# A change to a kernel

A Trainium2 kernel in raw Bass. Each change is traced through the code before it is run; then its result is given, and at the end why.

## The inputs

From the reference program:

~~~python
kernel_name = 'mk_decoder_postln_d2_seqx_r4_c7c674'
~~~

The reference program's inputs, by name, type and shape:

~~~text
x: float32 [2, 1024, 256]
ctx_1024: float32 [2, 64, 256]
mask_1x1xSxS2_fk1: float32 [1, 1, 1024, 64]
L0_attn_Wq: float32 [256, 256]
L0_attn_bq: float32 [256]
L0_attn_Wk: float32 [256, 256]
L0_attn_bk: float32 [256]
L0_attn_Wv: float32 [256, 256]
L0_attn_bv: float32 [256]
L0_attn_Wo: float32 [256, 256]
L0_attn_bo: float32 [256]
L0_xattn_wq_w: float32 [256, 256]
L0_xattn_wk_w: float32 [256, 256]
L0_xattn_wv_w: float32 [256, 256]
L0_xattn_dense_w: float32 [256, 256]
L0_xattn_wq_b: float32 [256]
L0_xattn_wk_b: float32 [256]
L0_xattn_wv_b: float32 [256]
L0_xattn_dense_b: float32 [256]
L0_ffn_weight: float32 [256, 256]
L0_ffn_bias: float32 [256]
L0_ffn_delta_w: float32 [256, 8]
L0_ffn_delta_act: float32 [1]
L1_attn_Wq: float32 [256, 1024]
L1_attn_bq: float32 [1024]
L1_attn_Wk: float32 [256, 256]
L1_attn_bk: float32 [256]
L1_attn_Wv: float32 [256, 256]
L1_attn_bv: float32 [256]
L1_attn_Wo: float32 [1024, 256]
L1_attn_bo: float32 [256]
L1_xattn_Wk: float32 [256, 256]
L1_xattn_bk: float32 [256]
L1_xattn_Wv: float32 [256, 256]
L1_xattn_bv: float32 [256]
L1_xattn_Wo: float32 [256, 256]
L1_xattn_bo: float32 [256]
L1_ffn_ln_gamma: float32 [256]
L1_ffn_ln_beta: float32 [256]
L1_ffn_router_w: float32 [8, 256]
L1_ffn_gate_up_w: float32 [8, 1024, 256]
L1_ffn_down_w: float32 [8, 256, 512]
~~~

## The kernel

This version passes the check below. Parts that the changes do not touch are left out, as marked.

~~~python
from contextlib import ExitStack, contextmanager
import numpy as np
import concourse.bass as bass
from concourse import mybir
F32 = mybir.dt.float32
F32R = mybir.dt.float32r
BF16 = mybir.dt.bfloat16
I32 = mybir.dt.int32
U32 = mybir.dt.uint32
ALU = mybir.AluOpType
ACT = mybir.ActivationFunctionType
AX = mybir.AxisListType
P = 128
BATCH, SEQ, D = 2, 1024, 256
# ... lines 15 to 18 left out
BANK = 512
WIDE = 2 * BANK
CHUNK = 64
GROUPS = WIDE // CHUNK
CTX = 64
HEADS = 16
DEPTH = D // HEADS
HALF_HEADS = HEADS // KD
NQ, NKV, HD = 16, 4, 64
# ... lines 28 to 35 left out
def need(engine, sem, count):
    if isinstance(count, int) and count <= 0:
        return
    engine.wait_ge(sem, count)
def apart(engine, waits_done):
    engine.sem_inc(waits_done, 1)
class Chain:
    def __init__(self, engine, sem, turn, steps):
        self.engine, self.sem, self.base, self.steps, self.n = engine, sem, turn * steps, steps, 0
    def __call__(self, instruction):
        self.n += 1
        instruction.then_inc(self.sem, 1)
        self.engine.wait_ge(self.sem, self.base + self.n)
    def end(self):
        assert self.n == self.steps, self.n
def lagged(engine, count, depth, step, turns=False):
    looped = (count - depth - 1) // UNROLL * UNROLL
    first = count - looped
    def take(t, turn, here):
        tiles = [t - lag if here(lag) else None for lag in range(depth + 1)]
        step(*tiles, turn % UNROLL) if turns else step(*tiles)
# ... lines 57 to 65 left out
        self.nc, self.ctx, self.dram, self.out = nc, ctx, dram, out
# ... lines 67 to 81 left out
    def sb(self, ctx, name, shape, dtype=F32):
        return ctx.enter_context(self.nc.sbuf_tensor(name, shape, dtype))
# ... lines 84 to 100 left out
class Tail:
    VARIANCE_STEPS = 2
    def __init__(self, core, ctx):
        self.core = core
# ... lines 105 to 108 left out
        self.rstd = core.sb(ctx, "tail_rstd", [P, 1])
        self.y_ready, self.y_read = core.sem("tail_y_ready"), core.sem("tail_y_read")
        self.resid_ready = core.sem("tail_resid_ready")
        self.var_ready, self.rstd_ready = core.sem("tail_var_ready"), core.sem("tail_rstd_ready")
        self.xn_ready, self.xn_stored = core.sem("tail_xn_ready"), core.sem("tail_xn_stored")
        self.xt_ready, self.xt_copied = core.sem("tail_xt_ready"), core.sem("tail_xt_copied")
        self.step = core.sem("tail_step")
        self.y = core.ps_y[:, 0:D]
        self.base = -TILES
    def begin(self, bias_row, xt_bank, last=False):
        self.bias_row, self.last = bias_row, last
        self.xt = xt_bank[:, D:2 * D].rearrange("p (k t) -> p k t", k=KD)
        self.base += TILES
    def pool_residual(self, pool, u):
        nc = self.core.nc
        nc.gpsimd.tensor_tensor(self.resid[:], self.core.x_nat[:, u, :], self.bias_row, ALU.add).then_inc(self.resid_ready, 1)
    def pool_rstd(self, pool, u):
        nc = self.core.nc
        pool.wait_ge(self.var_ready, self.base + u + 1)
        nc.gpsimd.tensor_tensor(self.rstd[:], self.var_eps[:], self.core.neg_half[:], ALU.pow).then_inc(self.rstd_ready, 1)
    def pool_store(self, pool, u):
        nc = self.core.nc
        pool.wait_ge(self.xn_ready, self.base + u + 1)
        apart(pool, self.core.pool_waited)
        nc.gpsimd.tensor_copy(self.core.x_nat[:, u, :], self.xn[:]).then_inc(self.xn_stored, 1)
    def dve_variance(self, dve, u):
        nc = self.core.nc
        link = Chain(dve, self.step, self.base + u, self.VARIANCE_STEPS)
        dve.wait_ge(self.y_ready, self.base + u + 1)
        dve.wait_ge(self.resid_ready, self.base + u + 1)
        need(dve, self.xn_ready, self.base + u)
        nc.vector.tensor_tensor(self.z[:], self.y, self.resid[:], ALU.add).then_inc(self.y_read, 1)
        dve.wait_ge(self.y_read, self.base + u + 1)
        link(nc.vector.bn_stats(self.stats[:], self.z[:]))
        apart(dve, self.core.dve_waited)
        link(nc.vector.bn_aggr(self.mv[:], self.stats[:]))
        nc.vector.tensor_scalar_add(self.var_eps[:], self.mv[:, 1:2], LN_EPS).then_inc(self.var_ready, 1)
        link.end()
    def dve_normalise(self, dve, u):
        nc = self.core.nc
        dve.wait_ge(self.rstd_ready, self.base + u + 1)
        if not self.last:
            need(dve, self.xt_ready, self.base + u)
        need(dve, self.xn_stored, self.base + u)
        nc.vector.tensor_scalar(self.xn[:], self.z[:], self.mv[:, 0:1], self.rstd[:, 0:1],
                                ALU.subtract, ALU.mult).then_inc(self.xn_ready, 1)
    def pe_output_free(self, pe, u):
        need(pe, self.y_read, self.base + u)
    def pe_transpose(self, pe, u):
        nc = self.core.nc
        pe.wait_ge(self.xn_ready, self.base + u + 1)
        need(pe, self.xt_copied, self.base + u)
        for k in range(KD):
            last = nc.tensor.transpose(self.xt[:, k, :], self.xn[:, k * P:(k + 1) * P], self.core.ident[:])
        last.then_inc(self.xt_ready, 1)
    def act_store_transposed(self, act, u):
        nc = self.core.nc
        act.wait_ge(self.xt_ready, self.base + u + 1)
        nc.scalar.copy(self.core.x_tr[:, :, bass.ds(u * P, P)], self.xt).then_inc(self.xt_copied, 1)
def stage_constants(core):
    nc = core.nc
    with nc.Block() as block:
        @block.gpsimd
        def _(pool):
            nc.gpsimd.memset(core.neg_half[:], -0.5).then_inc(core.consts_ready, 1)
            nc.gpsimd.memset(core.ident[:], 0.0).then_inc(core.ident_step, 1)
            pool.wait_ge(core.ident_step, 1)
            nc.gpsimd.affine_select(out=core.ident[:], in_=core.ident[:], compare_op=ALU.not_equal, fill=1.0, base=0,
                                    pattern=[[-1, P]], channel_multiplier=1).then_inc(core.consts_ready, 1)
            pool.wait_ge(core.consts_ready, 2)
def stage_chunk_attention(core, mx, prefetch):
    nc, dram = core.nc, core.dram
    x_tr = core.x_tr
    with core.stage() as ctx:
        wq, wk, wv, wo = (core.sb(ctx, f"ca_w{c}", [P, KD, D]) for c in "qkvo")
        bq, bk, bv = (core.sb(ctx, f"ca_b{c}", [P, KD]) for c in "qkv")
        bo_row = core.sb(ctx, "ca_bo", [P, D])
        k_tr = core.sb(ctx, "ca_k_tr", [P, KD, N])
        v_tr = core.sb(ctx, "ca_v_tr", [P, KD, N])
        vw = core.sb(ctx, "ca_vw", [P, TILES, D])
# ... lines 189 to 195 stand in the diff
        diag = core.sb(ctx, "ca_diag", [P, P])
        diag_tr = core.sb(ctx, "ca_diag_tr", [P, P])
        mx.begin(ctx)
        tail = core.tail
        tail.begin(bo_row[:], core.ps_ct)
        LAGS = 5
        loaded, proj_ready = core.sem("ca_loaded"), core.sem("ca_proj_ready")
        proj_copied = core.sem("ca_proj_copied")
        q_ready, q_copied = core.sem("ca_q_ready"), core.sem("ca_q_copied")
        s_ready, top_ready, e_ready = core.sem("ca_s_ready"), core.sem("ca_top_ready"), core.sem("ca_e_ready")
        recip_ready, probs_ready = core.sem("ca_recip_ready"), core.sem("ca_probs_ready")
        diag_ready, diag_tr_ready = core.sem("ca_diag_ready"), core.sem("ca_diag_tr_ready")
        diag_tr_copied, diag_zeroed = core.sem("ca_diag_tr_copied"), core.sem("ca_diag_zeroed")
        first_step, second_step = core.sem("ca_first_step"), core.sem("ca_second_step")
        wk_loaded, x_tr_loaded = core.sem("ca_wk_loaded"), [core.sem(f"ca_x_tr_loaded{n}") for n in range(N // BANK)]
        LOADS = 6
        SCALE = float(D) ** -0.5
        ps_scores = [core.ps_s, core.ps_e]
        banks = [core.ps_s[:, 0:BANK], core.ps_s[:, BANK:WIDE], core.ps_e[:, 0:BANK], core.ps_e[:, BANK:WIDE]]
        pieces = [(w, b, dst, h, n) for w, b, dst in ((wk, bk, k_tr), (wv, bv, v_tr)) for h in range(KD)
                  for n in range(N // BANK)]
        n_pieces = len(pieces) + TILES
        def bank_free(engine, g):
            need(engine, proj_copied, g - 3)
        with nc.Block() as block:
            @block.sync
            def _(sp):
                sp.dma_start(wk[:], dram["ca_wk"].rearrange("(k p) n -> p k n", p=P)).then_inc(wk_loaded, 16)
                sp.dma_start(bk[:], dram["ca_bk"]).then_inc(wk_loaded, 16)
                for n in range(N // BANK):
                    tokens = slice(n * BANK, (n + 1) * BANK)
                    sp.dma_start(x_tr[:, :, tokens], dram["x_tr"].rearrange("(k p) t -> p k t", p=P)[:, :, tokens]).then_inc(x_tr_loaded[n], 16)
                for dst, name in ((wv, "ca_wv"), (wo, "ca_wo"), (wq, "ca_wq")):
                    sp.dma_start(dst[:], dram[name].rearrange("(k p) n -> p k n", p=P)).then_inc(loaded, 16)
                for dst, name in ((bv, "ca_bv"), (bq, "ca_bq"), (bo_row, "ca_bo_row")):
                    sp.dma_start(dst[:], dram[name]).then_inc(loaded, 16)
                mx.load(sp)
                sp.dma_start(core.x_nat[:], dram["x"].rearrange("(n p) d -> p n d", p=P)).then_inc(core.x_loaded, 16)
                for weights in prefetch:
                    weights.load(sp)
            @block.tensor
            def _(pe):
                pe.wait_ge(wk_loaded, 16 * 2)
                for g, (w, _, _, h, n) in enumerate(pieces):
                    if g < N // BANK:
                        pe.wait_ge(x_tr_loaded[n], 16)
                    if g == len(pieces) // 2:
                        pe.wait_ge(loaded, 16 * LOADS)
                    bank_free(pe, g)
                    for k in range(KD):
                        last = nc.tensor.matmul(banks[g % 4], w[:, k, h * P:(h + 1) * P], x_tr[:, k, n * BANK:(n + 1) * BANK],
                                                start=(k == 0), stop=(k == KD - 1))
                    last.then_inc(proj_ready, 1)
                pe.wait_ge(proj_copied, len(pieces))
                for t in range(TILES):
                    g = len(pieces) + t
                    bank_free(pe, g)
                    for k in range(KD):
                        last = nc.tensor.matmul(banks[g % 4][:, 0:D], v_tr[:, k, t * P:(t + 1) * P], wo[:, k, :],
                                                start=(k == 0), stop=(k == KD - 1))
                    last.then_inc(proj_ready, 1)
                pe.wait_ge(proj_copied, n_pieces)
                mx.pe_transpose(pe)
                pe.wait_ge(mx.parts_ready, mx.PARTS + 1)
                def step(t, u1, u2, u3, u4, u5, turn):
                    if u1 is not None:
                        ps = ps_scores[(turn - 1) % 2]
                        pe.wait_ge(q_copied, u1 + 1)
                        need(pe, e_ready, u1 - 1)
                        for n in range(SEQ // BANK):
                            for k in range(KD):
                                last = nc.tensor.matmul(
                                    ps[:, n * BANK:(n + 1) * BANK], q_tr[:, k, :],
                                    k_tr[:, k, bass.ds((u1 // SEQ_TILES) * SEQ + n * BANK, BANK)],
                                    start=(k == 0), stop=(k == KD - 1))
                        last.then_inc(s_ready, 1)
                    if u5 is not None:
                        if u3 is not None:
                            pe.wait_ge(diag_tr_copied, u3)
                        tail.pe_transpose(pe, u5)
                    if u3 is not None:
                        pe.wait_ge(diag_ready, u3 + 1)
                        need(pe, diag_tr_copied, u3)
                        nc.tensor.transpose(core.ps_ct[:, 0:P], diag[:], core.ident[:]).then_inc(diag_tr_ready, 1)
                    if t is not None:
                        need(pe, q_copied, t)
                        for h in range(KD):
                            for k in range(KD):
                                last = nc.tensor.matmul(core.ps_q[:, h * P:(h + 1) * P], wq[:, k, h * P:(h + 1) * P],
                                                        x_tr[:, k, bass.ds(t * P, P)], start=(k == 0), stop=(k == KD - 1))
                        last.then_inc(q_ready, 1)
                    if u3 is not None:
                        pe.wait_ge(diag_tr_copied, u3 + 1)
                        tail.pe_output_free(pe, u3)
                        nc.tensor.matmul(tail.y, diag_tr[:], vw[:, u3, :], start=True, stop=True).then_inc(tail.y_ready, 1)
                lagged(pe, TILES, LAGS, step, turns=True)
            @block.scalar
            def _(act):
                act.wait_ge(wk_loaded, 16 * 2)
                for g in range(n_pieces):
                    if g == len(pieces) // 2:
                        mx.act_tanh(act)
                        act.wait_ge(loaded, 16 * LOADS)
                    act.wait_ge(proj_ready, g + 1)
                    if g < len(pieces):
                        _, b, dst, h, n = pieces[g]
                        nc.scalar.activation(dst[:, h, n * BANK:(n + 1) * BANK], banks[g % 4], ACT.Identity,
                                             bias=b[:, h:h + 1]).then_inc(proj_copied, 1)
                    else:
                        nc.scalar.copy(vw[:, g - len(pieces), :], banks[g % 4][:, 0:D]).then_inc(proj_copied, 1)
                def step(t, u1, u2, u3, u4, u5, turn):
                    if u3 is not None:
                        act.wait_ge(diag_tr_ready, u3 + 1)
                        need(act, tail.y_ready, tail.base + u3)
                        nc.scalar.copy(diag_tr[:], core.ps_ct[:, 0:P]).then_inc(diag_tr_copied, 1)
                    if u5 is not None:
                        tail.act_store_transposed(act, u5)
                    if t is not None:
                        act.wait_ge(q_ready, t + 1)
                        need(act, s_ready, t)
                        for h in range(KD):
                            last = nc.scalar.activation(q_tr[:, h, :], core.ps_q[:, h * P:(h + 1) * P], ACT.Identity,
                                                        bias=bq[:, h:h + 1])
                        last.then_inc(q_copied, 1)
                    if u1 is not None:
                        act.wait_ge(top_ready, u1 + 1)
                        need(act, probs_ready, u1 - 1)
                        buffer = (turn - 1) % 2
# ... lines 324 to 330 stand in the diff
            def _(dve):
                mx.dve_round(dve)
                mx.dve_split(dve)
# ... lines 334 to 352 stand in the diff
                        after = Chain(dve, second_step, u2, 1)
                        dve.wait_ge(probs_ready, u2 + 1)
                        after(nc.vector.reduce_sum(summed[:], probs[:].rearrange("p (m k) -> p k m", k=CHUNK), AX.X))
                        need(dve, diag_tr_ready, u2)
                        for half in range(P // CHUNK):
                            rows = slice(half * CHUNK, (half + 1) * CHUNK)
                            own = (u2 % SEQ_TILES) * P + half * CHUNK
                            last = nc.vector.tensor_tensor(diag[rows, rows], summed[rows, :],
                                                           probs[rows, bass.ds(own, CHUNK)], ALU.add)
                        last.then_inc(diag_ready, 1)
                        after.end()
                lagged(dve, TILES, LAGS, step, turns=True)
            @block.gpsimd
            def _(pool):
                mx.pool_tweak(pool)
                pool.wait_ge(core.x_loaded, 16)
                pool.wait_ge(loaded, 16 * LOADS)
                def step(t, u1, u2, u3, u4, u5, turn):
                    if u2 is not None:
                        pool.wait_ge(recip_ready, u2 + 1)
                        need(pool, diag_ready, u2)
                        nc.gpsimd.tensor_tensor(probs[:].rearrange("p (m k) -> p m k", k=CHUNK),
                                                e[turn % 2][:].rearrange("p (m k) -> p m k", k=CHUNK),
                                                recip[:].unsqueeze(2).to_broadcast([P, GROUPS, CHUNK]),
                                                ALU.mult).then_inc(probs_ready, 1)
                    if u4 is not None:
                        tail.pool_rstd(pool, u4)
                    if u3 is not None:
                        tail.pool_residual(pool, u3)
                    if u4 is not None:
                        tail.pool_store(pool, u4)
                lagged(pool, TILES, LAGS, step, turns=True)
class CrossWeights:
    def __init__(self, core, ctx, layer):
        self.pre, self.dram = f"xa{layer}", core.dram
        self.wq, self.wk, self.wv, self.wo = (core.sb(ctx, f"{self.pre}_w{c}", [P, KD, D]) for c in "qkvo")
        self.bq, self.bk = (core.sb(ctx, f"{self.pre}_b{c}", [P, KD]) for c in "qk")
        self.bv_row, self.bo_row = (core.sb(ctx, f"{self.pre}_b{c}_row", [P, D]) for c in "vo")
        self.ctx_tr = core.sb(ctx, f"{self.pre}_ctx_tr", [P, KD, BATCH * CTX])
        self.mask = core.sb(ctx, f"{self.pre}_mask", [P, SEQ_TILES, CTX]) if layer == 1 else None
        self.loaded = core.sem(f"{self.pre}_loaded")
        self.loads = 9 + (layer == 1)
    def load(self, sp):
        pre, dram = self.pre, self.dram
        for dst, name in ((self.wk, "wk"), (self.wv, "wv"), (self.wq, "wq"), (self.wo, "wo")):
            sp.dma_start(dst[:], dram[f"{pre}_{name}"].rearrange("(k p) n -> p k n", p=P)).then_inc(self.loaded, 16)
        sp.dma_start(self.ctx_tr[:], dram["ctx_tr"].rearrange("(k p) c -> p k c", p=P)).then_inc(self.loaded, 16)
        for dst, name in ((self.bq, "bq"), (self.bk, "bk"), (self.bv_row, "bv_row"), (self.bo_row, "bo_row")):
            sp.dma_start(dst[:], dram[f"{pre}_{name}"]).then_inc(self.loaded, 16)
        if self.mask is not None:
            sp.dma_start(self.mask[:], dram["mask"].rearrange("(n p) c -> p n c", p=P)).then_inc(self.loaded, 16)
def stage_cross_attention(core, layer, weights):
    nc, dram = core.nc, core.dram
    x_tr = core.x_tr
    pre = f"xa{layer}"
    PAIRS = HEADS // 2
    with core.stage() as ctx:
        wq, wk, wv, wo, bq, bk = weights.wq, weights.wk, weights.wv, weights.wo, weights.bq, weights.bk
        bv_row, bo_row, ctx_tr, mask = weights.bv_row, weights.bo_row, weights.ctx_tr, weights.mask
        loaded, LOADS = weights.loaded, weights.loads
        ctx_tr_twice = core.sb(ctx, f"{pre}_ctx_tr_twice", [P, KD, BATCH, 2, CTX])
        head_mask = core.sb(ctx, f"{pre}_head_mask", [P, HALF_HEADS])
        pair_mask = core.sb(ctx, f"{pre}_pair_mask", [P, 2])
        if layer == 1:
            mask_parts = core.sb(ctx, f"{pre}_mask_parts", [P, 2, SEQ_TILES, CTX], F32R)
            ident_r = core.sb(ctx, f"{pre}_ident", [P, P], F32R)
        k_tr = core.sb(ctx, f"{pre}_k_tr", [P, KD, BATCH * CTX])
        k_diag = core.sb(ctx, f"{pre}_k_diag", [P, BATCH, KD, HALF_HEADS, CTX])
        v_rows = core.sb(ctx, f"{pre}_v_rows", [P, BATCH, D])
        v_pairs = core.sb(ctx, f"{pre}_v_pairs", [P, BATCH, D])
        q_tr = core.sb(ctx, f"{pre}_q_tr", [P, KD, P])
        shifted = core.sb(ctx, f"{pre}_shifted", [P, WIDE])
        e = core.sb(ctx, f"{pre}_e", [P, WIDE])
        e_tr = core.sb(ctx, f"{pre}_e_tr", [P, PAIRS, P])
        top = core.sb(ctx, f"{pre}_top", [P, HEADS])
        total = core.sb(ctx, f"{pre}_total", [P, HEADS])
        recip = core.sb(ctx, f"{pre}_recip", [P, HEADS])
        mixed = core.sb(ctx, f"{pre}_mixed", [P, D])
        mixed_tr = core.sb(ctx, f"{pre}_mixed_tr", [P, KD, P])
        tail = core.tail
# ... lines 433 to 439 left out
        q_ready, q_copied, s_ready, shifted_ready = sem("q_ready"), sem("q_copied"), sem("s_ready"), sem("shifted_ready")
        e_ready, e_tr_ready, e_tr_copied = sem("e_ready"), sem("e_tr_ready"), sem("e_tr_copied")
        total_ready, mix_ready, mixed_ready = sem("total_ready"), sem("mix_ready"), sem("mixed_ready")
        mixed_tr_ready, mixed_tr_copied = sem("mixed_tr_ready"), sem("mixed_tr_copied")
        first_step, second_step = sem("first_step"), sem("second_step")
        masked = layer == 1
        SCORE_SCALE = 1.0 / float(np.float32(np.sqrt(np.float32(DEPTH))))
        with nc.Block() as block:
# ... lines 448 to 471 left out
            def _(pe):
# ... lines 473 to 487 left out
                def step(t, u1, u2, u3, u4, u5):
# ... lines 489 to 498 left out
                    if u2 is not None:
                        pe.wait_ge(e_ready, u2 + 1)
# ... lines 501 to 504 left out
                    if u1 is not None:
# ... lines 506 to 516 left out
                        last.then_inc(s_ready, 1)
# ... lines 518 to 540 left out
            def _(act):
                act.wait_ge(loaded, 16 * LOADS)
                act.wait_ge(ctx_proj, 1)
                for h in range(KD):
                    last = nc.scalar.activation(k_tr[:, h, :], core.ps_q[:, h * P:(h + 1) * P], ACT.Identity, bias=bk[:, h:h + 1])
                last.then_inc(k_copied, 1)
                def step(t, u1, u2, u3, u4, u5):
# ... lines 548 to 557 left out
                    if u1 is not None:
# ... lines 559 to 561 left out
                        nc.scalar.activation(e[:], shifted[:], ACT.Exp, scale=SCORE_SCALE).then_inc(e_ready, 1)
                    if t is not None:
                        act.wait_ge(q_ready, t + 1)
                        need(act, s_ready, t)
                        for h in range(KD):
                            last = nc.scalar.activation(q_tr[:, h, :], core.ps_q[:, h * P:(h + 1) * P], ACT.Identity,
                                                        bias=bq[:, h:h + 1])
# ... lines 569 to 571 left out
            def _(dve):
# ... lines 573 to 602 left out
                def step(t, u1, u2, u3, u4, u5):
                    if u4 is not None:
                        tail.dve_variance(dve, u4)
                    if u1 is not None:
                        link = Chain(dve, first_step, u1, 1)
                        dve.wait_ge(s_ready, u1 + 1)
                        link(nc.vector.reduce_max(top[:], scores, AX.X))
                        need(dve, e_ready, u1)
                        nc.vector.tensor_tensor(shifted[:].rearrange("p (m k) -> p m k", k=CTX), scores,
                                                top[:].unsqueeze(2).to_broadcast(by_head),
                                                ALU.subtract).then_inc(shifted_ready, 1)
                        link.end()
# ... lines 615 to 623 left out
                    if u1 is not None:
                        after = Chain(dve, second_step, u1, 1)
                        dve.wait_ge(e_ready, u1 + 1)
                        nc.vector.reduce_sum(total[:], e[:].rearrange("p (m k) -> p m k", k=CTX), AX.X).then_inc(total_ready, 1)
                        dve.wait_ge(total_ready, u1 + 1)
                        need(dve, mixed_ready, u1)
                        after(nc.vector.reciprocal(recip[:], total[:]))
                        after.end()
                lagged(dve, TILES, LAGS, step)
class Quantizer:
    MAGIC = 1.5 * 2.0 ** 23 * 0.5
    def __init__(self, nc, link, x, scaled, bits, amax, power, inverse, scale, blocks, out):
        self.nc, self.link, self.x, self.scaled, self.bits, self.out = nc, link, x, scaled, bits, out
# ... lines 637 to 641 left out
    def block_scales(self):
        v, link, amax, power = self.nc.vector, self.link, self.amax, self.power
        link(v.tensor_reduce(amax, self.by_block(self.x), AX.X, ALU.max, apply_absolute_value=True))
# ... lines 645 to 650 left out
        v, link, scaled = self.nc.vector, self.link, self.scaled
# ... lines 652 to 654 left out
        v, link = self.nc.vector, self.link
# ... lines 656 to 658 left out
        v, link = self.nc.vector, self.link
# ... lines 660 to 662 left out
class MxWeights:
# ... lines 664 to 667 left out
        self.core = core
# ... lines 669 to 676 left out
        core = self.core
# ... lines 678 to 695 left out
    def dve_round(self, dve):
# ... lines 697 to 701 left out
        link = Chain(dve, self.step, 0, self.STEPS)
# ... lines 703 to 714 left out
        link.end()
# ... lines 716 to 724 left out
    def dve_split(self, dve):
# ... lines 726 to 728 left out
        link = Chain(dve, self.parts_ready, 0, self.PARTS)
# ... lines 730 to 733 left out
        link.end()
def stage_mxfp4(core, weights):
# ... lines 736 to 740 left out
    with core.stage() as ctx:
# ... lines 742 to 758 left out
        with nc.Block() as block:
# ... lines 760 to 802 left out
            def _(dve):
# ... lines 804 to 808 left out
                def quantizer_of(g):
                    tiles = slice(g * BATCH_TILES, (g + 1) * BATCH_TILES)
                    return Quantizer(nc, Chain(dve, x_step, g, QSTEPS), core.x_nat[:, tiles, :].rearrange("p n d -> p (n d)"), x_scaled[:],
                                     bits[:], amax[:], power[:], inverse[:], weights.tweak[:, KD * NBLK:].to_broadcast([P, blocks]), blocks,
                                     x_q[:, tiles, :].rearrange("p n d -> p (n d)"))
                for g in range(TILES // BATCH_TILES + 1):
                    quantizer = quantizer_of(g) if g < TILES // BATCH_TILES else None
                    parts = () if quantizer is None else (quantizer.block_scales, quantizer.scale_values, quantizer.find_steps)
                    for i in range(BATCH_TILES):
# ... lines 818 to 822 left out
                        elif quantizer is not None:
                            quantizer.round_values().then_inc(xq_ready, 1)
                            quantizer.link.end()
# ... lines 826 to 848 left out
def stage_causal_attention(core, weights):
    nc, dram = core.nc, core.dram
    x_tr = core.x_tr
    R = NQ // NKV
# ... lines 853 to 885 left out
    def q_tile(m):
        j, turn = divmod(m, NKV)
        return j + 2 if turn == 0 and 0 <= j < SEQ_TILES - 2 else None
# ... lines 889 to 900 left out
    with core.stage() as ctx:
# ... lines 902 to 913 left out
        top = core.sb(ctx, "ga_top", [P, R, SEQ // BANK])
        neg_top = core.sb(ctx, "ga_neg_top", [P, R])
# ... lines 916 to 921 left out
        v_tr = [buffer[:].rearrange("p g t -> p (g t)") for buffer in att]
# ... lines 923 to 937 left out
        def tail_tile(m):
            j, turn = divmod(m, NKV)
            return j - 1 if turn == 1 and 1 <= j <= SEQ_TILES else None
        per_sequence = dict((name, sem(name)) for name in (
            "bank_ready", "bank_read", "raw_ready", "swap_done0", "swap_done1", "rope_step", "cos_done", "sin_done", "turned_ready", "hi_ready",
            "lo_ready", "v_tr_ready", "v_copied", "max_ready", "max_done", "parts_ready", "q_rows_ready", "score_ready",
            "e_ready", "e_used", "att_done", "dve_step"))
# ... lines 945 to 949 left out
        with nc.Block() as block:
            @block.vector
            def _(dve):
# ... lines 953 to 958 left out
                for buffer in q_rows:
                    nc.vector.memset(buffer[:].bitcast(F32), 0.0).then_inc(masks_ready, 1)
# ... lines 961 to 969 left out
        with nc.Fori(0, BATCH) as b:
            with nc.Block() as block:
# ... lines 972 to 982 left out
                def _(pe):
# ... lines 984 to 1036 left out
                    def score_block(m, kb):
# ... lines 1038 to 1041 left out
                        need(pe, s["e_ready"], unit - 1)
# ... lines 1043 to 1053 left out
                    def weigh_values(m, kb):
# ... lines 1055 to 1058 left out
                        pe.wait_ge(s["e_ready"], unit + 1)
# ... lines 1060 to 1090 left out
                def _(act):
                    act.wait_ge(loaded, 16 * LOADS)
                    act.wait_ge(bias_scaled, 1)
                    def copy_q(j, i):
# ... lines 1095 to 1098 left out
                        for g in range(PIECE):
                            t = i * PIECE + g
                            last = nc.scalar.activation(raw[r % 2][:, t * P:(t + 1) * P], bank_of(("q", j, i))[:, g * P:(g + 1) * P], ACT.Identity,
                                                        bias=bq[:, t:t + 1])
# ... lines 1103 to 1124 left out
                    for c in range(PAIRS):
                        for n in range(2):
                            copy_piece(("k", 2 * c + n), raw[c % 2][:, n * BANK:(n + 1) * BANK], bias=bk_scaled[:, c:c + 1], scale=K_SCALE)
# ... lines 1128 to 1135 left out
                    for c in range(PAIRS):
                        for n in range(2):
                            copy_piece(("v", 2 * c + n), v_tr[c][:, n * BANK:(n + 1) * BANK], bias=bv[:, c:c + 1])
# ... lines 1139 to 1152 left out
                    for m in STEPS:
                        if exists(m):
                            for kb in range(blocks(m)):
# ... lines 1156 to 1158 left out
                                nc.scalar.activation(e[unit % 3][:].rearrange("p h t -> p (h t)"), ps_score[unit % 2],
                                                     ACT.Exp).then_inc(s["e_ready"], 1)
# ... lines 1161 to 1197 left out
                def _(pool):
                    pool.wait_ge(loaded, 16 * LOADS)
                    link = Chain(pool, s["rope_step"], 0, 0)
# ... lines 1201 to 1213 left out
                def _(dve):
                    dve.wait_ge(masks_ready, 7)
                    link = Chain(dve, s["dve_step"], 0, 0)
# ... lines 1217 to 1223 left out
                    def find_maximum(m, w):
# ... lines 1225 to 1227 left out
                        nc.vector.reduce_max(top[:, h0:h0 + heads, part],
                                             ps_top[unit % 2][:, 0:heads * (k1 - k0)].rearrange("p (h k) -> p h k", h=heads),
                                             AX.X).then_inc(s["max_done"], 1)
                    def finish_maxima(m):
                        dve.wait_ge(s["max_done"], first_max[m + 1])
                        link(nc.vector.tensor_reduce(neg_top[:], top[:, :, 0:parts[m]], AX.X, ALU.max, negate=True))
                        if m >= 1:
                            dve.wait_ge(s["bank_ready"], use["rows", m - 2] + 1)
                        link(nc.vector.tensor_copy(top_parts[:, :, 0].bitcast(F32R), neg_top[:]))
                        nc.vector.tensor_tensor(top_parts[:, :, 1], neg_top[:], top_parts[:, :, 0], ALU.subtract).then_inc(s["parts_ready"], 1)
# ... lines 1238 to 1296 left out
def stage_experts(core, weights):
# ... lines 1298 to 1304 left out
    with core.stage() as ctx:
# ... lines 1306 to 1319 left out
        before = core.sb(ctx, "ex_before", [P, P], BF16)
# ... lines 1321 to 1374 left out
        with nc.Block() as block:
# ... lines 1376 to 1464 left out
            def _(dve):
                link = Chain(dve, dve_step, 0, 0)
# ... lines 1467 to 1486 left out
                link(nc.vector.reduce_max(per_token[:], logits[:], AX.X))
# ... lines 1488 to 1490 left out
                link(nc.vector.reduce_sum(per_token[:], probs[:], AX.X))
# ... lines 1492 to 1496 left out
                for i in range(2):
                    link(nc.vector.reduce_max(gates[:, i, :], probs[:], AX.X))
                    link(nc.vector.tensor_tensor(work[:], probs[:], gates[:, i, :].unsqueeze(2).to_broadcast(by_tile), ALU.is_equal))
                    link(nc.vector.tensor_tensor(work[:], work[:], order[:].unsqueeze(1).to_broadcast(by_tile), ALU.mult))
                    link(nc.vector.reduce_max(per_token[:], work[:], AX.X))
# ... lines 1502 to 1518 left out
                link(nc.vector.reduce_sum(expert_f[:], past[:], AX.X))
# ... lines 1520 to 1523 left out
                for i in range(2):
                    link(nc.vector.tensor_tensor(picks[i][:], picks[i][:], work[:], ALU.mult))
                    link(nc.vector.reduce_sum(slots_f[:, i, :], picks[i][:], AX.X))
# ... lines 1527 to 1651 left out
        with nc.Block() as block:
# ... lines 1653 to 1667 left out
            def _(dve):
                link = Chain(dve, last_step, 0, 0)
# ... lines 1670 to 1704 left out
        core = Core(nc, ctx, dram, out)
# ... lines 1706 to 1775 left out
~~~

## The check

Each version is built for the chip and then run in the instruction-level simulator with its race detector on. The run must end, and the outputs must be finite and agree with the reference within bounds. A version can fail by a data race, a semaphore race, a deadlock, NaN or inf, wrong values, a read of memory that it has not written, or a refusal by the build. The simulator fills memory that was never written with NaN and refuses most reads of bytes that still belong to an earlier tile.

## Change 1, to the kernel above

~~~diff
--- before.py
+++ after.py
@@ -189,7 +189,8 @@
         q_tr = core.sb(ctx, "ca_q_tr", [P, KD, P])
         e = [core.sb(ctx, f"ca_e{i}", [P, WIDE]) for i in range(2)]
         probs = core.sb(ctx, "ca_probs", [P, WIDE])
-        top, neg_top = (core.sb(ctx, f"ca_{n}", [P, GROUPS]) for n in ("top", "neg_top"))
+        top = core.sb(ctx, "ca_top", [P, GROUPS])
+        neg_top = [core.sb(ctx, f"ca_neg_top{i}", [P, GROUPS]) for i in range(2)]
         total = [core.sb(ctx, f"ca_total{i}", [P, GROUPS]) for i in range(2)]
         recip = core.sb(ctx, "ca_recip", [P, GROUPS])
         summed = core.sb(ctx, "ca_summed", [P, CHUNK])
@@ -324,7 +325,7 @@
                         for m in range(GROUPS):
                             keys = slice(m * CHUNK, (m + 1) * CHUNK)
                             last = nc.scalar.activation(e[buffer][:, keys], ps_scores[buffer][:, keys], ACT.Exp, scale=SCALE,
-                                                        bias=neg_top[:, m:m + 1], accum_out=total[buffer][:, m:m + 1])
+                                                        bias=neg_top[buffer][:, m:m + 1], accum_out=total[buffer][:, m:m + 1])
                         last.then_inc(e_ready, 1)
                 lagged(act, TILES, LAGS, step, turns=True)
             @block.vector
@@ -334,19 +335,20 @@
                 nc.vector.memset(diag[:], 0.0).then_inc(diag_zeroed, 1)
                 dve.wait_ge(diag_zeroed, 1)
                 def step(t, u1, u2, u3, u4, u5, turn):
+                    if u1 is not None:
+                        link = Chain(dve, first_step, u1, 1)
+                        dve.wait_ge(s_ready, u1 + 1)
+                        need(dve, top_ready, u1)
+                        link(nc.vector.reduce_max(top[:], ps_scores[(turn - 1) % 2].rearrange("p (m k) -> p m k", k=CHUNK), AX.X))
+                        need(dve, e_ready, u1 - 1)
+                        nc.vector.tensor_scalar_mul(neg_top[(turn - 1) % 2][:], top[:], -SCALE).then_inc(top_ready, 1)
+                        link.end()
                     if u2 is not None:
                         dve.wait_ge(e_ready, u2 + 1)
                         need(dve, probs_ready, u2)
                         nc.vector.reciprocal(recip[:], total[turn % 2][:]).then_inc(recip_ready, 1)
                     if u4 is not None:
                         tail.dve_variance(dve, u4)
-                    if u1 is not None:
-                        link = Chain(dve, first_step, u1, 1)
-                        dve.wait_ge(s_ready, u1 + 1)
-                        link(nc.vector.reduce_max(top[:], ps_scores[(turn - 1) % 2].rearrange("p (m k) -> p m k", k=CHUNK), AX.X))
-                        need(dve, e_ready, u1)
-                        nc.vector.tensor_scalar_mul(neg_top[:], top[:], -SCALE).then_inc(top_ready, 1)
-                        link.end()
                     if u4 is not None:
                         tail.dve_normalise(dve, u4)
                     if u2 is not None:
~~~

### Trace

1. Hunks in order.
   - Hunk 1 keeps `top` as one [P, 16] buffer and makes `neg_top` a list of two [P, 16] buffers, `ca_neg_top0` and `ca_neg_top1`.
   - Hunk 2 makes the Exp bias read `neg_top[buffer]`, with `buffer = (turn - 1) % 2`.
   - Hunk 3 moves the DVE `u1` block ahead of the reciprocal and `dve_variance`, adds `need(dve, top_ready, u1)`, relaxes `need(dve, e_ready, u1)` to `u1 - 1`, and writes `neg_top[(turn - 1) % 2]`.

2. Space, names and operands. Growth is one [P, 16] fp32 buffer, 64 bytes per partition before any padding; the total cannot be formed. Both uses of `neg_top` in the stage are indexed now. The bias is still a [P, 1] fp32 SBUF slice, and the multiply is SBUF to SBUF on DVE at the same partitions. Nothing here is illegal.

3. Does ACT read the buffer that DVE wrote for that tile? Both index by `(turn - 1) % 2` for the same `u1`, and ACT executes `act.wait_ge(top_ready, u1 + 1)`. Tile 0 is written before top_ready reaches 1, so no first read precedes its write. The unroll inside `lagged` is partly left out, but `ps_scores[(turn - 1) % 2]` already relies on the same alternation.

4. Can DVE overwrite a `neg_top` still in use? Tile 0 writes one buffer and tile 1 the other; both counts are skipped by `need` (-1 and 0). Tile 2 waits for e_ready 1, so Exp of tile 0 is complete. Tile 8 waits for 7, so tile 6 is finished, and tile 15 waits for 14, covering tile 13. The increment is on the last of 16 activations, and the Trainium skill's PSUM page calls the ScalarE queue strict FIFO. Distance two matches two buffers.

5. `top` is still single. Reduction u1 writes it, and multiply u1-1 reads it on the same engine. The Trainium skill's VectorE page warns that DRAIN does not make dependent DVE instructions safe, so queue order is not enough. The added `need(dve, top_ready, u1)` waits for the previous multiply's completion: at tile 1 it needs 1, at tile 15 it needs 15. Within a tile, `link(...)` waits for `first_step` before the multiply reads `top`. Both directions are held by semaphores.

6. Moving the block lets reduction u1 run while Exp u1-1 is active, since the wait for e_ready u2+1 now comes later. Is that a bank collision? At i=8, DVE reads tile 7 and ACT may read tile 6, in opposite halves of `[core.ps_s, core.ps_e]`; the projection addresses these as four separate banks. PE writes tile 8 into tile 6's pair only after e_ready 7. That wait also follows reduction 6, because Exp 6 waited for its top_ready. No shared bank arises.

7. Could `total` or `recip` lose protection? At i=8 the reciprocal reads tile 6 after e_ready 7. ACT next writes that `total` parity for tile 8, after `need(act, probs_ready, u1 - 1)` = 7, so the pool product of tile 6 is done, and that product waited for recip_ready 7. `recip` keeps `need(dve, probs_ready, u2)`.

8. Does the new order close a cycle? First trips: at i=1 DVE waits for s_ready 1, which PE gives after q_copied 1 from ACT's trip 0. At i=2, s_ready 2 needs q_copied 2, which ACT issues in trip 1 before Exp 0, and Exp 0 needs only top_ready 1 from DVE trip 1.
   Middle trip i=8: scores 7 come first on PE and need q_copied 8 (ACT trip 7) and e_ready 6. PE trip 7 before them needs diag_ready 4 and y_read up to tile 2, from DVE trips no later than 7. Then reciprocal 6 needs Exp 6, released by top_ready 7 in DVE trip 7. No dependency points to DVE work after its trip-8 wait.
   Last trips: at i=16, u1 is 15 and scores 15 need q_copied 16 from ACT trip 15. From i=17 the block vanishes.

9. Tail neighbours at i=8: variance 4 needs PE's trip-7 `y` and pool's trip-7 residual. Pool reaches rstd 4 after product 6, whose reciprocal DVE has already issued. `normalise` needs transpose 3, which PE issues in trip 8 after scores 7. `mv` is ordered to `normalise` by `link(nc.vector.bn_aggr(...))`, without help from the removed block; `z` by the y_read wait. Nothing in the tail used the block as a spacer.

10. Semaphore counts: top_ready still rises once per tile, only on DVE, and its new waiter asks for an earlier value of that monotone count. `first_step` remains one per tile.

11. No fault stands. The riskiest access is the overwrite of `neg_top` while the preceding Exp runs; the two buffers with `need(dve, e_ready, u1 - 1)` close it, and `need(dve, top_ready, u1)` closes the single `top`. The forecast is a pass, with slight doubt from the left-out part of `lagged`.

Verdict before the run: it passes the check (chance of passing: 93 in 100).

### Result

The version passed the check.

## Why change 1 passed

A near version failed with a data race:

~~~text
RaceCondition: Single-core race (core 0)
WRITE(ca_top) without proper synchronization with prior op READ(ca_top) which is DVE instruction #23, but this WRITE is only synchronized with DVE instructions through #22.
Prior Instruction I-868 : DVE TensorScalarPtr wait:S[ca_first_step]>=1 out=[dt.float32@ca_neg_top0_set:[[16, 128], [1, 16]]] in=[dt.float32@ca_top_set:[[16, 128], [1, 16]], -0.0625] op0=AluOpType.mult reverse0=False op1=AluOpType.bypass reverse1=False apply_transpose=False is_tensor_scalar_addr=False is_scalar_tensor_tensor=False is_tensor_tensor_scan=False negate_second_output=False  update:S[ca_top_ready]++1
[cut]
~~~

From that version to this one:

~~~diff
--- before.py
+++ after.py
@@ -339,4 +339,5 @@
                         link = Chain(dve, first_step, u1, 1)
                         dve.wait_ge(s_ready, u1 + 1)
+                        need(dve, top_ready, u1)
                         link(nc.vector.reduce_max(top[:], ps_scores[(turn - 1) % 2].rearrange("p (m k) -> p m k", k=CHUNK), AX.X))
                         need(dve, e_ready, u1 - 1)
~~~

The easiest break was the single `top` buffer. Before the change, `need(dve, e_ready, u1)` stood between one tile's multiply and the next. Exp of the previous tile had waited for its `top_ready`, so that wait also proved the multiply's read of `top` complete. It came after `reduce_max`, though: there the reduction was covered by other waits in between, such as the tail's and `dve.wait_ge(e_ready, u2 + 1)`, which stood ahead of it in the step.

The change moves the `u1` block to the head of the step, so those waits no longer precede the reduction in its own step, and it relaxes the Exp wait to `u1 - 1`. At tile 1 the trip before ran only the `u1` block on DVE, so no wait that proves that multiply complete is left between it and the reduction. `need(dve, top_ready, u1)` takes their place: the previous multiply has incremented `top_ready` to u1 before `top` is rewritten. For `neg_top`, two buffers and `need(dve, e_ready, u1 - 1)` suffice.

The near version lacks exactly that line. Its message names a WRITE of `ca_top` against the READ by I-868, the `TensorScalarPtr` multiply into `ca_neg_top0`, "only synchronized with DVE instructions through #22". The rule, that DVE queue order alone does not order these accesses, comes from the message. The Trainium skill's VectorE page states it for read-after-write.

The trace in hindsight. The forecast was right. Step 5 decided it: it found the single `top` and the added wait, with correct counts of 1 at tile 1 and 15 at tile 15. Its cited DRAIN warning covers read-after-write; the message supplies the write-after-read case.

The `neg_top` counts hold: tile 2 waits for 1, tile 8 for 7, tile 15 for 14.

Step 8 has two wrong numbers. In PE trip 7 `u3` is 4, so `pe.wait_ge(diag_ready, u3 + 1)` asks for 5, not 4, and `tail.pe_output_free(pe, u3)` asks for y_read up to tile 3, not tile 2. Both still come from DVE trips no later than 7, so the step's conclusion stands.

Step 3 leaned on the left-out part of `lagged`, and the pass settles that doubt for the simulator. Step 8's conclusion that there is no cycle is likewise borne out there. The pass settles nothing about the chip.

To carry over. When a DVE block is moved earlier and its wait on another engine is relaxed, check which wait had also proved the previous DVE read of a still-single buffer complete, and look for a semaphore wait that replaces it before the rewrite.
